# A change to a kernel

A Trainium2 kernel in Tile for eight cores. Each change is traced through the code before it is run; then its result is given, and at the end why.

## The inputs

From the reference program:

~~~python
kernel_name = 'mk_flamingo_gated_d2_seqx_r8_63ba83'
~~~

The reference program's inputs, by name, type and shape, before any split over the cores:

~~~text
x: bfloat16 [64, 64, 128]
ctx_1024: bfloat16 [64, 64, 128]
g_xattn: bfloat16 [2]
g_ffn: bfloat16 [2]
L0_xattn_Wq: bfloat16 [128, 128]
L0_xattn_bq: bfloat16 [128]
L0_xattn_Wk: bfloat16 [128, 128]
L0_xattn_bk: bfloat16 [128]
L0_xattn_Wv: bfloat16 [128, 128]
L0_xattn_bv: bfloat16 [128]
L0_ffn_centroids: bfloat16 [8, 128]
L0_ffn_ln_g: bfloat16 [8, 128]
L0_ffn_ln_b: bfloat16 [8, 128]
L0_ffn_w1: bfloat16 [8, 512, 128]
L0_ffn_b1: bfloat16 [8, 512]
L0_ffn_w2: bfloat16 [8, 128, 512]
L0_ffn_b2: bfloat16 [8, 128]
L1_xattn_Wq: bfloat16 [128, 128]
L1_xattn_bq: bfloat16 [128]
L1_xattn_Wk: bfloat16 [128, 128]
L1_xattn_bk: bfloat16 [128]
L1_xattn_Wv: bfloat16 [128, 128]
L1_xattn_bv: bfloat16 [128]
L1_ffn_wg_red: bfloat16 [16, 128]
L1_ffn_wg: bfloat16 [8, 16]
L1_ffn_w1: bfloat16 [8, 128, 512]
L1_ffn_b1: bfloat16 [8, 512]
L1_ffn_w2: bfloat16 [8, 512, 128]
L1_ffn_b2: bfloat16 [8, 128]
~~~

## The kernel

This version passes the check below.

~~~python
import math
import concourse.bass as bass
from concourse import mybir
ALL = ("core_a", "core_b", "hbm")
F32 = mybir.dt.float32
F16 = mybir.dt.float16
BF = mybir.dt.bfloat16
I32 = mybir.dt.int32
A = mybir.ActivationFunctionType
OP = mybir.AluOpType
AX = mybir.AxisListType
ET = mybir.EngineType
NT, E, C = 4, 8, 128
NS = E * C
EPS = 1e-5
def input_shard_spec():
    return {
        "x": (ALL, None, None),
        "ctx_1024": (ALL, None, None),
        "L0_ffn_w1": (ALL, None, None),
        "L0_ffn_w2": (ALL, None, None),
        "L0_ffn_ln_g": (ALL, None),
        "L0_ffn_ln_b": (ALL, None),
        "L0_ffn_b1": (ALL, None),
        "L1_ffn_w1": (ALL, None, None),
        "L1_ffn_w2": (ALL, None, None),
        "L1_ffn_b1": (ALL, None),
    }
def kernel(tc, ins, outs):
    nc = tc.nc
    v, s, g, pe = nc.vector, nc.scalar, nc.gpsimd, nc.tensor
    out = outs[0]
    with (
        tc.sbuf_pool(name="c", bufs=1) as cp,
        tc.sbuf_pool(name="w", bufs=3) as wp,
        tc.psum_pool(name="pm", bufs=2) as pm,
        tc.psum_pool(name="ph", bufs=3) as ph,
        tc.psum_pool(name="py", bufs=2) as py,
        tc.psum_pool(name="pacc", bufs=1) as pacc,
    ):
        def ct(shape, dt, name):
            return cp.tile(shape, dt, name=name)
        def bank(name):
            return pm.tile([128, 512], F32, name=name, tag="pm")
        def bank2(name):
            return ph.tile([128, 512], F32, name=name, tag="pp")
        tok = lambda ap: ap.rearrange("b s d -> (b s) d").rearrange("(T p j) d -> p T j d", p=128, j=2)
        xb = ct([128, NT, 128], BF, "xb")
        cb = ct([128, NT, 128], BF, "cb")
        w1n = ct([128, 4, 128], BF, "w1n")
        w2n = ct([128, 512], BF, "w2n")
        wqkv = ct([128, 6, 128], BF, "wqkv")
        cols = ct([128, 8], BF, "cols")
        gt = ct([128, 4], BF, "gt")
        bvb = ct([128, 2, 128], BF, "bvb")
        b1r = ct([1, 2, 512], BF, "b1r")
        cen = ct([8, 128], BF, "cen")
        wgr = ct([16, 128], BF, "wgr")
        wg = ct([8, 16], BF, "wg")
        b2b = ct([128, 2, E, 128], BF, "b2b")
        w1o = ct([128, 512], BF, "w1o")
        mine = ct([128, 2, 1024], BF, "mine")
        ident = ct([128, 128], BF, "ident")
        ones = ct([128, 128], BF, "ones")
        U = ct([128, 128], BF, "U")
        Cm = ct([128, 128], BF, "Cm")
        identh = ct([128, 128], F16, "identh")
        iotah = ct([128, NS], F16, "iotah")
        sli = ct([128, E], I32, "sli")
        slot = ct([128, E], F32, "slot")
        fi = ct([128, E], F32, "fi")
        rev = ct([128, NT, E], F32, "rev")
        ec = ct([128, NT, E], BF, "ec")
        eps1 = ct([128, 1], F32, "eps1")
        eps2 = ct([128, 1], F32, "eps2")
        one = ct([128, 1], F32, "one")
        negm = ct([128, 128], BF, "negm")
        posm = ct([128, 128], BF, "posm")
        lnsc = ct([128, 1], F32, "lnsc")
        glb = ct([128, 2], BF, "glb")
        gcol = ct([128, 1], F32, "gcol")
        b1h = ct([1, 2, 512], BF, "b1h")
        tg = ct([128, 4], F32, "tg")
        every = ct([128, 2, E, 1024], BF, "every")
        GT = ct([128, 2, 128], BF, "GT")
        u = ct([128, 2], BF, "u")
        wvT = ct([128, 2, 128], BF, "wvT")
        V = ct([128, 2, 4, 128], BF, "V")
        cT = ct([128, 2, 4, 64], BF, "cT")
        Kt = ct([128, 2, 2, 4, 64], BF, "Kt")
        UC = ct([128, 2, 2, 64], F32, "UC")
        gw = ct([128, 2, 2, E], BF, "gw")
        order = tc.manual_schedule(engines={ET.PE, ET.DVE, ET.Activation, ET.Pool, ET.SP})
        order.__enter__()
        nc.sync.dma_start(out=xb[:].rearrange("p (T j) d -> p T j d", j=2), in_=tok(ins["x"][:, :, :]))
        nc.scalar.dma_start(out=wqkv[:, 0, :], in_=ins["L0_xattn_Wq"][:, :])
        nc.sync.dma_start(out=wqkv[:, 1, :], in_=ins["L0_xattn_Wk"][:, :])
        nc.scalar.dma_start(out=cb[:].rearrange("p (T j) d -> p T j d", j=2), in_=tok(ins["ctx_1024"][:, :, :]))
        s.preload_act_table_set("natural_log_exp_and_others")
        nc.sync.dma_start(out=w1n[:], in_=ins["L0_ffn_w1"][0, :, :].rearrange("(p c) d -> p c d", c=4))
        nc.sync.dma_start(out=w2n[:], in_=ins["L0_ffn_w2"][0, :, :])
        nc.sync.dma_start(out=cols[:, 2:3], in_=ins["L0_ffn_ln_g"][:, :].rearrange("o d -> d o"))
        nc.sync.dma_start(out=wqkv[:, 2, :], in_=ins["L0_xattn_Wv"][:, :])
        nc.sync.dma_start(out=bvb[:, 0, :], in_=ins["L0_xattn_bv"][:].partition_broadcast(128))
        nc.sync.dma_start(out=cen[:], in_=ins["L0_ffn_centroids"][:, :])
        nc.sync.dma_start(out=wg[:], in_=ins["L1_ffn_wg"][:, :])
        nc.sync.dma_start(out=wgr[:], in_=ins["L1_ffn_wg_red"][:, :])
        nc.sync.dma_start(out=b2b[:, 0, :, :], in_=ins["L0_ffn_b2"][:, :].partition_broadcast(128))
        nc.sync.dma_start(out=wqkv[:, 3, :], in_=ins["L1_xattn_Wq"][:, :])
        nc.sync.dma_start(out=wqkv[:, 4, :], in_=ins["L1_xattn_Wk"][:, :])
        nc.sync.dma_start(out=wqkv[:, 5, :], in_=ins["L1_xattn_Wv"][:, :])
        nc.sync.dma_start(out=cols[:, 1:2], in_=ins["L1_xattn_bq"][:].unsqueeze(1))
        nc.sync.dma_start(out=bvb[:, 1, :], in_=ins["L1_xattn_bv"][:].partition_broadcast(128))
        nc.sync.dma_start(out=w1o[:], in_=ins["L1_ffn_w1"][0, :, :])
        nc.sync.dma_start(out=mine[:, 1, 512:1024], in_=ins["L1_ffn_w2"][0, :, :].rearrange("(p c) d -> p (c d)", c=4))
        nc.sync.dma_start(out=b1r[:, 1, :], in_=ins["L1_ffn_b1"][:, :])
        nc.sync.dma_start(out=b2b[:, 1, :, :], in_=ins["L1_ffn_b2"][:, :].partition_broadcast(128))
        v.memset(ones[:], 1.0)
        v.memset(eps1[:], EPS)
        v.memset(eps2[:], EPS * EPS)
        v.memset(one[:], 1.0)
        v.memset(lnsc[:], -0.5 * math.log(128.0))
        v.memset(negm[:], -1.0 / 128)
        v.memset(posm[:], 1.0 / 128)
        g.affine_select(out=ident[:], in_=ones[:], compare_op=OP.is_equal, fill=0.0, base=0, pattern=[[-1, 128]], channel_multiplier=1)
        g.dma_start(out=cols[:, 0:1], in_=ins["L0_xattn_bq"][:].unsqueeze(1))
        g.dma_start(out=cols[:, 3:4], in_=ins["L0_ffn_ln_b"][:, :].rearrange("o d -> d o"))
        g.dma_start(out=b1r[:, 0, :], in_=ins["L0_ffn_b1"][:, :])
        g.dma_start(out=gt[:, 0:2], in_=ins["g_xattn"][:].partition_broadcast(128))
        g.dma_start(out=gt[:, 2:4], in_=ins["g_ffn"][:].partition_broadcast(128))
        g.tensor_scalar(Cm[:], ident[:], -1.0 / 128, None, OP.add)
        g.tensor_tensor(glb[:, 0:1], cols[:, 3:4], cols[:, 2:3], OP.subtract)
        g.tensor_scalar(glb[:, 0:1], glb[:, 0:1], 1.0 / 128, None, OP.mult)
        g.tensor_copy(gcol[:], cols[:, 2:3])
        g.tensor_scalar(b1h[:, 0, :], b1r[:, 0, :], 1.0 / 128, None, OP.mult)
        g.affine_select(out=U[:], in_=ones[:], compare_op=OP.is_gt, fill=0.0, base=0, pattern=[[1, 128]], channel_multiplier=-1)
        g.iota(iotah[:], pattern=[[1, NS]], base=0, channel_multiplier=0, allow_small_or_imprecise_dtypes=True)
        def bank3(name):
            return py.tile([128, 512], F32, name=name, tag="py")
        def transposes(src, mk=None):
            pb = (mk or bank)("pm_t")[:].bitcast(BF)[:, 0:len(src) * 128].rearrange("p (a b) -> p a b", b=128)
            for i, a in enumerate(src):
                pe.transpose(pb[:, i, :], a, ident[:])
            return pb
        def halves(ap):
            return ap.rearrange("p (T j) d -> p j T d", j=2)
        def stats(st, mv, x, ts):
            for t in ts:
                v.bn_stats(st[:, t, :], x[:, t, :])
            for t in ts:
                v.bn_aggr(mv[:, t, :], st[:, t, :])
        def rsq(dst, src, mul, eps, bias=0.0):
            s.activation(dst, src, A.Ln, scale=mul, bias=eps)
            s.activation(dst, dst, A.Exp, scale=-0.5, bias=bias)
        def attn_weights_pe(l, mk):
            pg = mk("pm_g")
            pe.matmul(pg[:, 0:128], lhsT=wqkv[:, 3 * l + 1, :], rhs=wqkv[:, 3 * l, :], start=True, stop=True)
            pe.matmul(pg[:, 128:129], lhsT=wqkv[:, 3 * l + 1, :], rhs=cols[:, l:l + 1], start=True, stop=True)
            return pg
        def attn_weights(l, pg):
            gm = ct([128, 1], F32, f"gm{l}")
            v.reduce_sum(gm[:], pg[:, 0:128], axis=AX.X)
            v.tensor_scalar(gm[:], gm[:], -1.0 / 128, None, OP.mult)
            v.tensor_scalar(GT[:, l, :], pg[:, 0:128], gm[:], None, OP.add)
            v.tensor_copy(u[:, l:l + 1], pg[:, 128:129])
        def key_bias(l, mk, scale):
            pu = mk("pm_u")
            for T in range(2):
                for w in range(4):
                    pe.matmul(pu[32 * w:32 * w + 32, T * 64:T * 64 + 64], lhsT=u[:, l:l + 1].to_broadcast([128, 32]), rhs=cT[:, T, w, :], start=True, stop=True)
            s.activation(UC[:, l, :, :].rearrange("p T k -> p (T k)"), pu[:, 0:128], A.Identity, scale=scale)
        def values_t(l, mk):
            pt = transposes([wqkv[:, 3 * l + 2, :]], mk)
            s.copy(wvT[:, l, :], pt[:, 0, :])
        def values(l, mk):
            pv = mk("pm_v")
            pe.matmul(pv[:].rearrange("p (w d) -> p w d", w=4), lhsT=posm[:], rhs=bvb[:, l, :].unsqueeze(1).to_broadcast([128, 4, 128]), start=True, stop=False, skip_group_check=True)
            for T in range(2):
                for w in range(4):
                    pe.matmul(pv[64 * T:64 * T + 64, w * 128:(w + 1) * 128], lhsT=cT[:, T, w, :], rhs=wvT[:, l, :], start=False, stop=True, skip_group_check=True)
            s.copy(V[:, l, :, :].rearrange("p q d -> p (q d)"), pv[:])
        def scores(l, xT, j, mk):
            S = mk("pm_S")[:, 0:128].rearrange("p (T k) -> p T k", T=2)
            for T in range(2):
                for w in range(4):
                    pe.matmul(S[32 * w:32 * w + 32, T, :], lhsT=xT[:, j, T, 32 * w:32 * w + 32], rhs=Kt[:, l, T, w, :], start=True, stop=True)
            return S
        def nothing():
            pass
        def attend(l, x, S, r, name, fills):
            nm = ct([128, 2, 2], F32, name + "nm")
            Sd = ct([128, 2, 2, 64], F32, name + "Sd")
            Ex = ct([128, 2, 2, 64], BF, name + "E")
            sm = ct([128, 2, 2], F32, name + "sm")
            ETr = ct([128, 2, 128], BF, name + "ET")
            for j in range(2):
                for T in range(2):
                    t = 2 * T + j
                    v.scalar_tensor_tensor(Sd[:, j, T, :], S[j][:, T, :], r[:, t:t + 1], UC[:, l, T, :], OP.mult, OP.add)
                v.reduce_max(nm[:, j, :], Sd[:, j, :, :], axis=AX.X, negate=True)
            fills[0]()
            x2 = ct([128, NT, 128], BF, name + "x")
            x2b = x2
            for j in range(2):
                for T in range(2):
                    s.activation(Ex[:, j, T, :], Sd[:, j, T, :], A.Exp, bias=nm[:, j, T:T + 1], accum_out=sm[:, j, T:T + 1])
                pt = transposes([Ex[:, j, :, :].rearrange("p a b -> p (a b)")])
                s.copy(ETr[:, j, :], pt[:, 0, :])
                fills[1 + j]()
            for j in range(2):
                v.reciprocal(sm[:, j, :], sm[:, j, :])
                v.tensor_scalar(sm[:, j, :], sm[:, j, :], tg[:, l:l + 1], None, OP.mult)
                for T in range(2):
                    t = 2 * T + j
                    pO = (bank3 if j == 0 else bank2)("pO")
                    for w in range(4):
                        pe.matmul(pO[32 * w:32 * w + 32, 0:128],
                                  lhsT=ETr[64 * T:64 * T + 64, j, 32 * w:32 * w + 32],
                                  rhs=V[64 * T:64 * T + 64, l, w, :], start=True, stop=True,
                                  tile_position=(64 * T, 32 * w))
                    v.scalar_tensor_tensor(x2[:, t, :], pO[:, 0:128], sm[:, j, T:T + 1], x[:, t, :], OP.mult, OP.add)
            return x2, x2b
        def turn_half(xT, x_, j, mk):
            pt = transposes([x_[:, 2 * T + j, :] for T in range(2)], mk)
            s.copy(xT[:, j, :, :], pt)
        def share(l):
            with tc.collective(replica_groups=[list(range(8))], shared_outs=[every[:, l, :, :]], sems=1) as cc:
                (recv,) = cc.sems
                cc.remote_dma_broadcast_einops(every[:, l, :, :], mine[:, l, :], remote_sem=recv, repeat="R p f -> S p R f")
                cc.wait_inc(recv, 16, acquire=[every[:, l, :, :]])
        def split_gate(l, pu):
            v.tensor_copy(gw[:, l, 0, :], pu)
            v.tensor_tensor(gw[:, l, 1, :], pu, gw[:, l, 0, :], OP.subtract)
        def logits(l, xT):
            plg = bank("pm_lg")
            for j in range(2):
                for T in range(2):
                    t = 2 * T + j
                    for i in range(2):
                        pe.matmul(plg[:, t * 8:t * 8 + 8], lhsT=xT[:, j, T, :], rhs=gw[:, l, i, :], start=(i == 0), stop=(i == 1))
            return plg[:, 0:32].rearrange("p (t e) -> p t e", e=8)
        def route(lg, name, fill=nothing):
            mx = ct([128, NT], F32, name + "mx")
            v.reduce_max(mx[:], lg, axis=AX.X)
            d = ct([128, NT, E], F32, name + "d")
            v.tensor_tensor(d[:], lg, mx[:].unsqueeze(2).to_broadcast([128, NT, E]), OP.subtract)
            eq = ct([128, NT, E], F32, name + "eq")
            v.scalar_tensor_tensor(eq[:], d[:], 0.0, rev[:], OP.is_equal, OP.mult)
            m2 = ct([128, NT], F32, name + "m2")
            v.reduce_max(m2[:], eq[:], axis=AX.X)
            oh = ct([128, NT, E], BF, name + "oh")
            v.tensor_tensor(oh[:], eq[:], m2[:].unsqueeze(2).to_broadcast([128, NT, E]), OP.is_equal)
            pr = bank("pm_r")
            R = pr[:, 0:32].rearrange("p (t e) -> p t e", e=E)
            pe.matmul(R, lhsT=ones[:], rhs=ec[:], start=True, stop=False, skip_group_check=True)
            pe.matmul(R, lhsT=U[:], rhs=oh[:], start=False, stop=False, skip_group_check=True)
            for t in range(NT - 1):
                pe.matmul(R[:, t + 1:NT, :], lhsT=ones[:], rhs=oh[:, t, :].unsqueeze(1).to_broadcast([128, NT - 1 - t, E]), start=False, stop=(t == 2), skip_group_check=True)
            fill()
            g1 = ct([128, NT, E], F32, name + "g1")
            v.tensor_tensor(g1[:], R, oh[:], OP.mult)
            pos = ct([128, NT], F32, name + "pos")
            v.reduce_sum(pos[:], g1[:], axis=AX.X)
            return d, mx, oh, pos
        def ffn(l, xh, pos, name, func, fills):
            P = ct([128, NT, NS], BF, name + "P")
            xs = ct([128, NS], BF, name + "xs")
            posh = ct([128, NT], F16, name + "posh")
            prow = ct([128, 512], F16, name + "prow")
            PT = ct([128, E, 512], BF, name + "PT")
            ysb = ct([128, E, 128], BF, name + "y")
            def place(e):
                v.tensor_scalar(PT[:, e, :], prow[:], slot[:, e:e + 1], None, OP.is_equal)
            v.tensor_copy(posh[:], pos[:])
            pp = bank3("pm_p")
            for t in range(NT):
                pe.matmul(pp[:, t * 128:(t + 1) * 128], lhsT=posh[:, t:t + 1].to_broadcast([128, 128]), rhs=identh[:], start=True, stop=True)
            s.copy(prow[:], pp[:])
            px = [bank2("px") for _ in range(2)]
            for t in range(NT):
                v.tensor_scalar(P[:, t, :], iotah[:], pos[:, t:t + 1], None, OP.is_equal)
                for i in range(2):
                    pe.matmul(px[i][:], lhsT=xh[:, t, :], rhs=P[:, t, i * 512:i * 512 + 512], start=(t == 0), stop=(t == 3))
            fills.get("gather", nothing)()
            for e in range(4):
                place(e)
            s.activation(xs[:, 0:512], px[0][:], A.Identity, bias=one[:])
            v.tensor_scalar(xs[:, 512:1024], px[1][:], 1.0, None, OP.add)
            acc = pacc.tile([128, 512], F32, name="acc", tag="acc")
            W = every[:, l, :, :]
            hs, ys = {}, {}
            def hidden(e):
                hp = ph.tile([128, 4, 128], F32, name="pp", tag="pp")
                for c in range(4):
                    pe.matmul(hp[:, c, :], lhsT=W[:, e, c * 128:(c + 1) * 128], rhs=xs[:, e * C:(e + 1) * C], start=True, stop=True)
                hs[e] = wp.tile([128, 4, 128], BF, name="h", tag="h")
                s.activation(hs[e][:], hp[:], func)
            def down(e):
                q = e // 2
                if e % 2 == 0:
                    ys[q] = bank3("y")
                for c in range(4):
                    pe.matmul(ys[q][:, (e % 2) * 128:(e % 2) * 128 + 128], lhsT=hs[e][:, c, :], rhs=W[:, e, 512 + c * 128:512 + (c + 1) * 128], start=(c == 0), stop=(c == 3))
                if e % 2 == 1:
                    v.tensor_tensor(ysb[:, 2 * q:2 * q + 2, :], ys[q][:, 0:256].rearrange("p (a d) -> p a d", a=2), b2b[:, l, 2 * q:2 * q + 2, :], OP.add)
            def scatter(q):
                for t in (0, 2, 1, 3):
                    for e in (2 * q, 2 * q + 1):
                        pe.matmul(acc[:, t * 128:(t + 1) * 128], lhsT=PT[:, e, t * 128:(t + 1) * 128], rhs=ysb[:, e, :], start=(e == 0 and t == 0), stop=(e == 7), skip_group_check=True)
            hidden(0)
            hidden(1)
            hidden(2)
            for e in range(E):
                if e < 4:
                    place(4 + e)
                down(e)
                fills.get(e, nothing)()
                if e + 3 < E:
                    hidden(e + 3)
                if e % 2 == 0 and e > 1:
                    scatter(e // 2 - 1)
            fills.get("last", nothing)()
            scatter(3)
            return acc
        def normalised(x, mv, r, name):
            nb = ct([128, NT], F32, name + "nb")
            g.tensor_scalar(nb[:], mv[:, :, 0], -1.0, None, OP.mult)
            g.tensor_tensor(nb[:], nb[:], r[:], OP.mult)
            xh = ct([128, NT, 128], BF, name + "xh")
            for t in range(NT):
                s.activation(xh[:, t, :], x[:, t, :], A.Identity, scale=r[:, t:t + 1], bias=nb[:, t:t + 1])
            return xh
        st = ct([128, NT, 6], F32, "st")
        mv0 = ct([128, NT, 2], F32, "mv0")
        for t in range(NT):
            v.bn_stats(st[:, t, :], xb[:, t, :])
        x0T = ct([128, 2, 2, 128], BF, "x0T")
        turn_half(x0T, xb, 0, bank)
        turn_half(x0T, xb, 1, bank)
        pg = attn_weights_pe(0, bank2)
        attn_weights(0, pg)
        pts = [transposes([cb[:, 2 * T + j, :] for j in range(2)], mk) for T, mk in ((0, bank3), (1, bank2))]
        for T in range(2):
            (s.copy if T else v.tensor_copy)(cT[:, T, :, :].rearrange("p w (j i) -> p j w i", j=2), pts[T].rearrange("p j (w i) -> p j w i", w=4))
        for t in range(NT):
            v.bn_aggr(mv0[:, t, :], st[:, t, :])
        for T, mk in ((0, bank3), (1, bank2)):
            pk = mk("pm_k")
            pe.matmul(pk[:, 0:256], lhsT=GT[:, 0, :], rhs=cT[:, T, :, :].rearrange("p w k -> p (w k)"), start=True, stop=True)
            (s.copy if T else v.tensor_copy)(Kt[:, 0, T, :, :].rearrange("p w k -> p (w k)"), pk[:, 0:256])
        r0 = ct([128, NT], F32, "r0")
        rsq(r0[:], mv0[:, :, 1], 1.0, eps1[:], lnsc[:])
        key_bias(0, bank2, 128 ** -0.5)
        S = [scores(0, x0T, j, bank) for j in range(2)]
        values_t(0, bank2)
        w1raw = ct([128, 512], BF, "w1raw")
        w2v = w2n[:].rearrange("p (f c) -> p c f", c=4)
        cenT = ct([128, 8], BF, "cenT")
        values(0, bank2)
        pt1 = transposes([w1n[:, c, :] for c in range(4)], bank2)
        pt2 = transposes([w2v[:, c, :] for c in range(4)], bank2)
        pc1 = bank2("pm_c")
        pe.transpose(pc1[:].bitcast(BF)[:, 0:8], cen[:], ident[0:8, 0:8])
        def fill00():
            v.tensor_copy(cenT[:], pc1[:].bitcast(BF)[:, 0:8])
            s.activation(tg[:], gt[:], A.Exp, scale=2.0)
        def fill01():
            s.copy(w1raw[:], pt1.rearrange("p c f -> p (c f)"))
            v.tensor_scalar(tg[:], tg[:], 1.0, None, OP.add)
            v.reciprocal(tg[:], tg[:])
            v.tensor_scalar(tg[:], tg[:], -2.0, 1.0, OP.mult, OP.add)
        def fill02():
            s.copy(mine[:, 0, 512:1024].rearrange("p (c f) -> p c f", c=4), pt2)
            pc2 = bank("pm_c")
            pe.matmul(pc2[:, 0:8], lhsT=Cm[:], rhs=cenT[:], start=True, stop=True)
            split_gate(0, pc2[:, 0:8])
        x1, x1b = attend(0, xb, S, r0, "a0", (fill00, fill01, fill02))
        pd = bank3("pm_d")
        pe.matmul(pd[:], lhsT=glb[:, 0:1].to_broadcast([128, 128]), rhs=w1raw[:], start=True, stop=False)
        pe.matmul(pd[:].rearrange("p (c f) -> p c f", c=4), lhsT=ones[0:1, :], rhs=b1h[:, 0, :].rearrange("o (f c) -> o c f", c=4), start=False, stop=True)
        v.scalar_tensor_tensor(mine[:, 0, 0:512], w1raw[:], gcol[:], pd[:], OP.mult, OP.add)
        g.iota(sli[:], pattern=[[C, E]], base=0, channel_multiplier=1)
        g.tensor_copy(slot[:], sli[:])
        g.tensor_copy(fi[:], iotah[:, 0:E])
        g.tensor_scalar(rev[:], fi[:].unsqueeze(1).to_broadcast([128, NT, E]), -1.0, 8.0, OP.mult, OP.add)
        g.tensor_copy(ec[:], fi[:].unsqueeze(1).to_broadcast([128, NT, E]))
        g.tensor_copy(identh[:], ident[:])
        wgf = ct([8, 16], F32, "wgf")
        sq = ct([8, 16], F32, "sq")
        nrm = ct([8, 1], F32, "nrm")
        wgu = ct([8, 16], BF, "wgu")
        wguT = ct([16, 8], BF, "wguT")
        gu = ct([128, 2, 8], BF, "gu")
        g.tensor_copy(wgf[:], wg[:])
        g.tensor_tensor(sq[:], wgf[:], wgf[:], OP.mult)
        x1T = ct([128, 2, 2, 128], BF, "x1T")
        turn_half(x1T, x1b, 0, bank)
        turn_half(x1T, x1b, 1, bank)
        mv = ct([128, NT, 2], F32, "f0mv")
        stats(st, mv, x1, (0, 2, 1, 3))
        r1 = ct([128, NT], F32, "f0r1")
        r2 = ct([128, NT], F32, "f0r2")
        lg = logits(0, x1T)
        v.reduce_sum(nrm[:], sq[:], axis=AX.X)
        rsq(r2[:], mv[:, :, 1], 1.0 + EPS, eps2[:])
        xh = normalised(x1, mv, r2, "f0")
        rsq(r1[:], mv[:, :, 1], 1.0, eps1[:])
        v.tensor_scalar(nrm[:], nrm[:], 1e-8, None, OP.max)
        s.activation(nrm[:], nrm[:], A.Ln)
        s.activation(nrm[:], nrm[:], A.Exp, scale=-0.5)
        d, mx, oh, pos = route(lg, "f0")
        al = ct([128, NT], F32, "al")
        r1g = ct([128, NT], F32, "r1g")
        base = ct([128, NT, 128], F32, "base")
        g.tensor_scalar(r1g[:], r1[:], tg[:, 2:3], None, OP.mult)
        g.tensor_tensor(al[:], mx[:], r1[:], OP.mult)
        share(0)
        for t in range(NT):
            g.tensor_scalar(base[:, t, :], x1[:, t, :], mv[:, t, 0:1], r1g[:, t:t + 1], OP.subtract, OP.mult)
        g.tensor_tensor(base[:], base[:], x1[:], OP.add)
        g.tensor_scalar(b1h[:, 1, :], b1r[:, 1, :], 1.0 / 128, None, OP.mult)
        L = {}
        def gather_fill():
            L["pd"] = bank("pm_d")
            pe.matmul(L["pd"][:], lhsT=negm[:], rhs=w1o[:], start=True, stop=False)
            pe.matmul(L["pd"][:], lhsT=ones[0:1, :], rhs=b1h[:, 1, :], start=False, stop=True)
            L["pg"] = attn_weights_pe(1, bank)
            s.activation(al[:], al[:], A.Exp, scale=-1.0)
        def f0():
            v.tensor_scalar(wgu[:], wgf[:], nrm[:], None, OP.mult)
            v.tensor_scalar(al[:], al[:], 1.0, None, OP.add)
        def f1():
            pd1 = L["pd"]
            v.tensor_tensor(mine[:, 1, 0:512].rearrange("p (c f) -> p c f", c=4), w1o[:].rearrange("p (f c) -> p c f", c=4), pd1[:].rearrange("p (f c) -> p c f", c=4), OP.add)
        def f3():
            attn_weights(1, L["pg"])
            L["pc"] = bank("pm_c")
            pe.transpose(L["pc"][:].bitcast(BF)[0:16, 0:8], wgu[:], ident[0:8, 0:8])
            v.tensor_copy(wguT[:], L["pc"][:].bitcast(BF)[0:16, 0:8])
        def f5():
            L["pu"] = bank("pm_c")
            pe.matmul(L["pu"][:, 0:8], lhsT=wgr[:], rhs=wguT[:], start=True, stop=True)
            v.tensor_copy(gu[:, 0, :], L["pu"][:, 0:8])
            v.tensor_tensor(gu[:, 1, :], L["pu"][:, 0:8], gu[:, 0, :], OP.subtract)
            v.reciprocal(al[:], al[:])
            v.tensor_scalar(al[:], al[:], tg[:, 2:3], None, OP.mult)
        def last():
            pk = bank("pm_k")
            pe.matmul(pk[:], lhsT=GT[:, 1, :], rhs=cT[:].rearrange("p T w k -> p (T w k)"), start=True, stop=True)
            s.copy(Kt[:, 1, :, :, :].rearrange("p T w k -> p (T w k)"), pk[:])
            key_bias(1, bank2, 1.0)
            values_t(1, bank2)
        acc = ffn(0, xh, pos, "f0", A.Relu, {"gather": gather_fill, 0: f0, 1: f1, 3: f3, 5: f5, "last": last})
        pu = bank("pm_c")
        for i in range(2):
            pe.matmul(pu[:, 0:8], lhsT=Cm[:], rhs=gu[:, i, :], start=(i == 0), stop=(i == 1))
        split_gate(1, pu[:, 0:8])
        share(1)
        values(1, bank2)
        x2 = ct([128, NT, 128], BF, "x2")
        x2b = x2
        x2T = ct([128, 2, 2, 128], BF, "x2T")
        mv = ct([128, NT, 2], F32, "a1mv")
        ra = ct([128, NT], F32, "a1r")
        tj = lambda ap, j: ap.rearrange("p (T j) -> p j T", j=2)[:, j, :]
        S = []
        for j in range(2):
            for T in range(2):
                t = 2 * T + j
                v.scalar_tensor_tensor(x2[:, t, :], acc[:, t * 128:(t + 1) * 128], al[:, t:t + 1], base[:, t, :], OP.mult, OP.add)
            stats(st, mv, x2, (j, 2 + j))
            turn_half(x2T, x2b, j, bank)
            rsq(tj(ra[:], j), tj(mv[:, :, 1], j), 1.0, eps1[:])
            S.append(scores(1, x2T, j, bank2))
        x3, x3b = attend(1, x2, S, ra, "a1", (nothing,) * 3)
        x3T = ct([128, 2, 2, 128], BF, "x3T")
        turn_half(x3T, x3b, 0, bank)
        turn_half(x3T, x3b, 1, bank)
        mv = ct([128, NT, 2], F32, "f1mv")
        stats(st, mv, x3, (0, 2, 1, 3))
        r1 = ct([128, NT], F32, "f1r1")
        rsq(r1[:], mv[:, :, 1], 1.0, eps1[:])
        lg = logits(1, x3T)
        xh = normalised(x3, mv, r1, "f1")
        d, mx, oh, pos = route(lg, "f1")
        sc = ct([128, NT], F32, "sc")
        ex = ct([128, NT, E], F32, "ex")
        g.tensor_tensor(ex[:], d[:], r1[:].unsqueeze(2).to_broadcast([128, NT, E]), OP.mult)
        s.activation(ex[:], ex[:], A.Exp)
        s.preload_act_table_set("gelu_and_others")
        def f0():
            v.reduce_sum(sc[:], ex[:], axis=AX.X)
        def f1():
            v.reciprocal(sc[:], sc[:])
            v.tensor_scalar(sc[:], sc[:], tg[:, 3:4], None, OP.mult)
        acc = ffn(1, xh, pos, "f1", A.Gelu, {0: f0, 1: f1})
        xo = ct([128, NT, 128], BF, "xo")
        allx = ct([128, 2, 8, 256], BF, "allx")
        ov = out[:, :, :].rearrange("b s d -> (b s) d").rearrange("(r T p j) d -> p T r j d", p=128, T=2, j=2)
        for t in range(NT):
            v.scalar_tensor_tensor(xo[:, t, :], acc[:, t * 128:(t + 1) * 128], sc[:, t:t + 1], x3[:, t, :], OP.mult, OP.add)
        with tc.collective(replica_groups=[list(range(8))], shared_outs=[allx[:]], sems=2) as cc:
            for T in range(2):
                cc.remote_dma_broadcast_einops(allx[:, T, :, :], xo[:, 2 * T:2 * T + 2, :].rearrange("p j d -> p (j d)"), remote_sem=cc.sems[T], repeat="R p f -> S p R f")
            for T in range(2):
                cc.wait_inc(cc.sems[T], 16, acquire=[allx[:, T, :, :]])
        for T in range(2):
            for r in range(0, 8, 4):
                (nc.sync if r == 0 else nc.scalar).dma_start(out=ov[:, T, r:r + 4, :, :], in_=allx[:, T, r:r + 4, :].rearrange("p r (j d) -> p r j d", j=2))
        order.__exit__(None, None, None)
~~~

## The check

Each version is built for the chip and then run in the instruction-level simulator with its race detector on. The run must end, and the outputs must be finite and agree with the reference within bounds. A version can fail by a data race, a semaphore race, a deadlock, NaN or inf, wrong values, a read of memory that it has not written, or a refusal by the build. The simulator fills memory that was never written with NaN and refuses most reads of bytes that still belong to an earlier tile. Tile gives a tile its slot at its first write; tiles of one tag take their slots in the order in which the code first writes them, while other ready work may be reordered; a deadlock over slots is found when the kernel is built.

## Change 1, to the kernel above

~~~diff
--- before.py
+++ after.py
@@ -79,7 +79,6 @@
         lnsc = ct([128, 1], F32, "lnsc")
         glb = ct([128, 2], BF, "glb")
         gcol = ct([128, 1], F32, "gcol")
-        b1h = ct([1, 2, 512], BF, "b1h")
         tg = ct([128, 4], F32, "tg")
         every = ct([128, 2, E, 1024], BF, "every")
         GT = ct([128, 2, 128], BF, "GT")
@@ -132,7 +131,6 @@
         g.tensor_tensor(glb[:, 0:1], cols[:, 3:4], cols[:, 2:3], OP.subtract)
         g.tensor_scalar(glb[:, 0:1], glb[:, 0:1], 1.0 / 128, None, OP.mult)
         g.tensor_copy(gcol[:], cols[:, 2:3])
-        g.tensor_scalar(b1h[:, 0, :], b1r[:, 0, :], 1.0 / 128, None, OP.mult)
         g.affine_select(out=U[:], in_=ones[:], compare_op=OP.is_gt, fill=0.0, base=0, pattern=[[1, 128]], channel_multiplier=-1)
         g.iota(iotah[:], pattern=[[1, NS]], base=0, channel_multiplier=0, allow_small_or_imprecise_dtypes=True)
         def bank3(name):
@@ -170,14 +168,15 @@
                     pe.matmul(pu[32 * w:32 * w + 32, T * 64:T * 64 + 64], lhsT=u[:, l:l + 1].to_broadcast([128, 32]), rhs=cT[:, T, w, :], start=True, stop=True)
             s.activation(UC[:, l, :, :].rearrange("p T k -> p (T k)"), pu[:, 0:128], A.Identity, scale=scale)
         def values_t(l, mk):
-            pt = transposes([wqkv[:, 3 * l + 2, :]], mk)
-            s.copy(wvT[:, l, :], pt[:, 0, :])
+            return transposes([wqkv[:, 3 * l + 2, :]], mk)
         def values(l, mk):
             pv = mk("pm_v")
             pe.matmul(pv[:].rearrange("p (w d) -> p w d", w=4), lhsT=posm[:], rhs=bvb[:, l, :].unsqueeze(1).to_broadcast([128, 4, 128]), start=True, stop=False, skip_group_check=True)
             for T in range(2):
                 for w in range(4):
                     pe.matmul(pv[64 * T:64 * T + 64, w * 128:(w + 1) * 128], lhsT=cT[:, T, w, :], rhs=wvT[:, l, :], start=False, stop=True, skip_group_check=True)
+            return pv
+        def values_copy(l, pv):
             s.copy(V[:, l, :, :].rearrange("p q d -> p (q d)"), pv[:])
         def scores(l, xT, j, mk):
             S = mk("pm_S")[:, 0:128].rearrange("p (T k) -> p T k", T=2)
@@ -187,29 +186,33 @@
             return S
         def nothing():
             pass
+        def warm(n):
+            heat = pacc.tile([128, 512], F32, name="heat", tag="acc")
+            for _ in range(n):
+                pe.matmul(heat[:, 0:128], lhsT=ident[:], rhs=ident[:], start=True, stop=True)
         def attend(l, x, S, r, name, fills):
             nm = ct([128, 2, 2], F32, name + "nm")
             Sd = ct([128, 2, 2, 64], F32, name + "Sd")
             Ex = ct([128, 2, 2, 64], BF, name + "E")
             sm = ct([128, 2, 2], F32, name + "sm")
             ETr = ct([128, 2, 128], BF, name + "ET")
+            x2 = ct([128, NT, 128], BF, name + "x")
             for j in range(2):
                 for T in range(2):
                     t = 2 * T + j
                     v.scalar_tensor_tensor(Sd[:, j, T, :], S[j][:, T, :], r[:, t:t + 1], UC[:, l, T, :], OP.mult, OP.add)
                 v.reduce_max(nm[:, j, :], Sd[:, j, :, :], axis=AX.X, negate=True)
-            fills[0]()
-            x2 = ct([128, NT, 128], BF, name + "x")
-            x2b = x2
             for j in range(2):
                 for T in range(2):
-                    s.activation(Ex[:, j, T, :], Sd[:, j, T, :], A.Exp, bias=nm[:, j, T:T + 1], accum_out=sm[:, j, T:T + 1])
+                    s.activation(Ex[:, j, T, :], Sd[:, j, T, :], A.Exp, bias=nm[:, j, T:T + 1])
+                fills[j]()
                 pt = transposes([Ex[:, j, :, :].rearrange("p a b -> p (a b)")])
-                s.copy(ETr[:, j, :], pt[:, 0, :])
-                fills[1 + j]()
+                v.tensor_copy(ETr[:, j, :], pt[:, 0, :])
+                fills[2 + j]()
+            v.reduce_sum(sm[:], Ex[:], axis=AX.X)
+            v.reciprocal(sm[:], sm[:])
+            v.tensor_scalar(sm[:], sm[:], tg[:, l:l + 1], None, OP.mult)
             for j in range(2):
-                v.reciprocal(sm[:, j, :], sm[:, j, :])
-                v.tensor_scalar(sm[:, j, :], sm[:, j, :], tg[:, l:l + 1], None, OP.mult)
                 for T in range(2):
                     t = 2 * T + j
                     pO = (bank3 if j == 0 else bank2)("pO")
@@ -219,7 +222,7 @@
                                   rhs=V[64 * T:64 * T + 64, l, w, :], start=True, stop=True,
                                   tile_position=(64 * T, 32 * w))
                     v.scalar_tensor_tensor(x2[:, t, :], pO[:, 0:128], sm[:, j, T:T + 1], x[:, t, :], OP.mult, OP.add)
-            return x2, x2b
+            return x2
         def turn_half(xT, x_, j, mk):
             pt = transposes([x_[:, 2 * T + j, :] for T in range(2)], mk)
             s.copy(xT[:, j, :, :], pt)
@@ -233,6 +236,7 @@
             v.tensor_tensor(gw[:, l, 1, :], pu, gw[:, l, 0, :], OP.subtract)
         def logits(l, xT):
             plg = bank("pm_lg")
+            warm(3)
             for j in range(2):
                 for T in range(2):
                     t = 2 * T + j
@@ -248,6 +252,7 @@
             v.scalar_tensor_tensor(eq[:], d[:], 0.0, rev[:], OP.is_equal, OP.mult)
             m2 = ct([128, NT], F32, name + "m2")
             v.reduce_max(m2[:], eq[:], axis=AX.X)
+            warm(16)
             oh = ct([128, NT, E], BF, name + "oh")
             v.tensor_tensor(oh[:], eq[:], m2[:].unsqueeze(2).to_broadcast([128, NT, E]), OP.is_equal)
             pr = bank("pm_r")
@@ -271,6 +276,7 @@
             ysb = ct([128, E, 128], BF, name + "y")
             def place(e):
                 v.tensor_scalar(PT[:, e, :], prow[:], slot[:, e:e + 1], None, OP.is_equal)
+            warm(6)
             v.tensor_copy(posh[:], pos[:])
             pp = bank3("pm_p")
             for t in range(NT):
@@ -282,10 +288,13 @@
                 for i in range(2):
                     pe.matmul(px[i][:], lhsT=xh[:, t, :], rhs=P[:, t, i * 512:i * 512 + 512], start=(t == 0), stop=(t == 3))
             fills.get("gather", nothing)()
-            for e in range(4):
+            for e in range(2):
                 place(e)
-            s.activation(xs[:, 0:512], px[0][:], A.Identity, bias=one[:])
+            for i in range(2):
+                s.activation(xs[:, i * 256:i * 256 + 256], px[0][:, i * 256:i * 256 + 256], A.Identity, bias=one[:])
             v.tensor_scalar(xs[:, 512:1024], px[1][:], 1.0, None, OP.add)
+            place(2)
+            place(3)
             acc = pacc.tile([128, 512], F32, name="acc", tag="acc")
             W = every[:, l, :, :]
             hs, ys = {}, {}
@@ -324,8 +333,7 @@
             return acc
         def normalised(x, mv, r, name):
             nb = ct([128, NT], F32, name + "nb")
-            g.tensor_scalar(nb[:], mv[:, :, 0], -1.0, None, OP.mult)
-            g.tensor_tensor(nb[:], nb[:], r[:], OP.mult)
+            v.scalar_tensor_tensor(nb[:], mv[:, :, 0], -1.0, r[:], OP.mult, OP.mult)
             xh = ct([128, NT, 128], BF, name + "xh")
             for t in range(NT):
                 s.activation(xh[:, t, :], x[:, t, :], A.Identity, scale=r[:, t:t + 1], bias=nb[:, t:t + 1])
@@ -339,46 +347,46 @@
         turn_half(x0T, xb, 1, bank)
         pg = attn_weights_pe(0, bank2)
         attn_weights(0, pg)
+        for t in range(NT):
+            v.bn_aggr(mv0[:, t, :], st[:, t, :])
         pts = [transposes([cb[:, 2 * T + j, :] for j in range(2)], mk) for T, mk in ((0, bank3), (1, bank2))]
         for T in range(2):
             (s.copy if T else v.tensor_copy)(cT[:, T, :, :].rearrange("p w (j i) -> p j w i", j=2), pts[T].rearrange("p j (w i) -> p j w i", w=4))
-        for t in range(NT):
-            v.bn_aggr(mv0[:, t, :], st[:, t, :])
+        r0 = ct([128, NT], F32, "r0")
+        rsq(r0[:], mv0[:, :, 1], 1.0, eps1[:], lnsc[:])
+        pt1 = transposes([w1n[:, c, :] for c in range(4)], bank)
         for T, mk in ((0, bank3), (1, bank2)):
             pk = mk("pm_k")
             pe.matmul(pk[:, 0:256], lhsT=GT[:, 0, :], rhs=cT[:, T, :, :].rearrange("p w k -> p (w k)"), start=True, stop=True)
             (s.copy if T else v.tensor_copy)(Kt[:, 0, T, :, :].rearrange("p w k -> p (w k)"), pk[:, 0:256])
-        r0 = ct([128, NT], F32, "r0")
-        rsq(r0[:], mv0[:, :, 1], 1.0, eps1[:], lnsc[:])
         key_bias(0, bank2, 128 ** -0.5)
-        S = [scores(0, x0T, j, bank) for j in range(2)]
-        values_t(0, bank2)
+        ptv = values_t(0, bank2)
+        S = [scores(0, x0T, j, mk) for j, mk in ((0, bank3), (1, bank))]
+        s.copy(wvT[:, 0, :], ptv[:, 0, :])
         w1raw = ct([128, 512], BF, "w1raw")
         w2v = w2n[:].rearrange("p (f c) -> p c f", c=4)
         cenT = ct([128, 8], BF, "cenT")
-        values(0, bank2)
-        pt1 = transposes([w1n[:, c, :] for c in range(4)], bank2)
+        s.copy(w1raw[:], pt1.rearrange("p c f -> p (c f)"))
+        pv = values(0, bank2)
         pt2 = transposes([w2v[:, c, :] for c in range(4)], bank2)
-        pc1 = bank2("pm_c")
-        pe.transpose(pc1[:].bitcast(BF)[:, 0:8], cen[:], ident[0:8, 0:8])
+        pd = bank3("pm_d")
+        pe.matmul(pd[:], lhsT=glb[:, 0:1].to_broadcast([128, 128]), rhs=w1raw[:], start=True, stop=False)
+        pe.matmul(pd[:].rearrange("p (c f) -> p c f", c=4), lhsT=posm[0:1, :], rhs=b1r[:, 0, :].rearrange("o (f c) -> o c f", c=4), start=False, stop=True)
         def fill00():
-            v.tensor_copy(cenT[:], pc1[:].bitcast(BF)[:, 0:8])
+            values_copy(0, pv)
+        def fill01():
             s.activation(tg[:], gt[:], A.Exp, scale=2.0)
-        def fill01():
-            s.copy(w1raw[:], pt1.rearrange("p c f -> p (c f)"))
+            s.copy(mine[:, 0, 512:1024].rearrange("p (c f) -> p c f", c=4), pt2)
+        def fill02():
+            v.scalar_tensor_tensor(mine[:, 0, 0:512], w1raw[:], gcol[:], pd[:], OP.mult, OP.add)
+        def fill03():
             v.tensor_scalar(tg[:], tg[:], 1.0, None, OP.add)
             v.reciprocal(tg[:], tg[:])
             v.tensor_scalar(tg[:], tg[:], -2.0, 1.0, OP.mult, OP.add)
-        def fill02():
-            s.copy(mine[:, 0, 512:1024].rearrange("p (c f) -> p c f", c=4), pt2)
-            pc2 = bank("pm_c")
-            pe.matmul(pc2[:, 0:8], lhsT=Cm[:], rhs=cenT[:], start=True, stop=True)
-            split_gate(0, pc2[:, 0:8])
-        x1, x1b = attend(0, xb, S, r0, "a0", (fill00, fill01, fill02))
-        pd = bank3("pm_d")
-        pe.matmul(pd[:], lhsT=glb[:, 0:1].to_broadcast([128, 128]), rhs=w1raw[:], start=True, stop=False)
-        pe.matmul(pd[:].rearrange("p (c f) -> p c f", c=4), lhsT=ones[0:1, :], rhs=b1h[:, 0, :].rearrange("o (f c) -> o c f", c=4), start=False, stop=True)
-        v.scalar_tensor_tensor(mine[:, 0, 0:512], w1raw[:], gcol[:], pd[:], OP.mult, OP.add)
+        x1 = x1b = attend(0, xb, S, r0, "a0", (fill00, fill01, fill02, fill03))
+        pc1 = bank("pm_c")
+        pe.transpose(pc1[:].bitcast(BF)[:, 0:8], cen[:], ident[0:8, 0:8])
+        s.copy(cenT[:], pc1[:].bitcast(BF)[:, 0:8])
         g.iota(sli[:], pattern=[[C, E]], base=0, channel_multiplier=1)
         g.tensor_copy(slot[:], sli[:])
         g.tensor_copy(fi[:], iotah[:, 0:E])
@@ -393,6 +401,7 @@
         gu = ct([128, 2, 8], BF, "gu")
         g.tensor_copy(wgf[:], wg[:])
         g.tensor_tensor(sq[:], wgf[:], wgf[:], OP.mult)
+        share(0)
         x1T = ct([128, 2, 2, 128], BF, "x1T")
         turn_half(x1T, x1b, 0, bank)
         turn_half(x1T, x1b, 1, bank)
@@ -400,31 +409,33 @@
         stats(st, mv, x1, (0, 2, 1, 3))
         r1 = ct([128, NT], F32, "f0r1")
         r2 = ct([128, NT], F32, "f0r2")
+        pc2 = bank3("pm_c")
+        pe.matmul(pc2[:, 0:8], lhsT=Cm[:], rhs=cenT[:], start=True, stop=True)
+        split_gate(0, pc2[:, 0:8])
         lg = logits(0, x1T)
         v.reduce_sum(nrm[:], sq[:], axis=AX.X)
         rsq(r2[:], mv[:, :, 1], 1.0 + EPS, eps2[:])
+        v.tensor_scalar(nrm[:], nrm[:], 1e-8, None, OP.max)
         xh = normalised(x1, mv, r2, "f0")
         rsq(r1[:], mv[:, :, 1], 1.0, eps1[:])
-        v.tensor_scalar(nrm[:], nrm[:], 1e-8, None, OP.max)
         s.activation(nrm[:], nrm[:], A.Ln)
         s.activation(nrm[:], nrm[:], A.Exp, scale=-0.5)
         d, mx, oh, pos = route(lg, "f0")
         al = ct([128, NT], F32, "al")
         r1g = ct([128, NT], F32, "r1g")
         base = ct([128, NT, 128], F32, "base")
-        g.tensor_scalar(r1g[:], r1[:], tg[:, 2:3], None, OP.mult)
-        g.tensor_tensor(al[:], mx[:], r1[:], OP.mult)
-        share(0)
-        for t in range(NT):
-            g.tensor_scalar(base[:, t, :], x1[:, t, :], mv[:, t, 0:1], r1g[:, t:t + 1], OP.subtract, OP.mult)
-        g.tensor_tensor(base[:], base[:], x1[:], OP.add)
-        g.tensor_scalar(b1h[:, 1, :], b1r[:, 1, :], 1.0 / 128, None, OP.mult)
+        mvf0 = mv
         L = {}
         def gather_fill():
             L["pd"] = bank("pm_d")
             pe.matmul(L["pd"][:], lhsT=negm[:], rhs=w1o[:], start=True, stop=False)
-            pe.matmul(L["pd"][:], lhsT=ones[0:1, :], rhs=b1h[:, 1, :], start=False, stop=True)
+            pe.matmul(L["pd"][:], lhsT=posm[0:1, :], rhs=b1r[:, 1, :], start=False, stop=True)
             L["pg"] = attn_weights_pe(1, bank)
+            v.tensor_scalar(r1g[:], r1[:], tg[:, 2:3], None, OP.mult)
+            v.tensor_tensor(al[:], mx[:], r1[:], OP.mult)
+            for t in range(NT):
+                g.tensor_scalar(base[:, t, :], x1[:, t, :], mvf0[:, t, 0:1], r1g[:, t:t + 1], OP.subtract, OP.mult)
+            g.tensor_tensor(base[:], base[:], x1[:], OP.add)
             s.activation(al[:], al[:], A.Exp, scale=-1.0)
         def f0():
             v.tensor_scalar(wgu[:], wgf[:], nrm[:], None, OP.mult)
@@ -449,14 +460,15 @@
             pe.matmul(pk[:], lhsT=GT[:, 1, :], rhs=cT[:].rearrange("p T w k -> p (T w k)"), start=True, stop=True)
             s.copy(Kt[:, 1, :, :, :].rearrange("p T w k -> p (T w k)"), pk[:])
             key_bias(1, bank2, 1.0)
-            values_t(1, bank2)
+            ptv = values_t(1, bank2)
+            s.copy(wvT[:, 1, :], ptv[:, 0, :])
         acc = ffn(0, xh, pos, "f0", A.Relu, {"gather": gather_fill, 0: f0, 1: f1, 3: f3, 5: f5, "last": last})
         pu = bank("pm_c")
         for i in range(2):
             pe.matmul(pu[:, 0:8], lhsT=Cm[:], rhs=gu[:, i, :], start=(i == 0), stop=(i == 1))
         split_gate(1, pu[:, 0:8])
         share(1)
-        values(1, bank2)
+        pv1 = values(1, bank2)
         x2 = ct([128, NT, 128], BF, "x2")
         x2b = x2
         x2T = ct([128, 2, 2, 128], BF, "x2T")
@@ -472,7 +484,7 @@
             turn_half(x2T, x2b, j, bank)
             rsq(tj(ra[:], j), tj(mv[:, :, 1], j), 1.0, eps1[:])
             S.append(scores(1, x2T, j, bank2))
-        x3, x3b = attend(1, x2, S, ra, "a1", (nothing,) * 3)
+        x3 = x3b = attend(1, x2, S, ra, "a1", (lambda: values_copy(1, pv1), nothing, nothing, nothing))
         x3T = ct([128, 2, 2, 128], BF, "x3T")
         turn_half(x3T, x3b, 0, bank)
         turn_half(x3T, x3b, 1, bank)
~~~

### Trace

1. Hunks in order.
 - `b1h` and its Pool scaling go. Two matmuls will read `b1r` with `posm` instead.
 - `values_t` returns its bank. `values` returns `pv`, and the copy into `V` becomes `values_copy`.
 - `warm(n)` is new: PE matmuls into a `heat` tile of tag `acc` (pacc, one slot), never read.
 - `attend`: `accum_out` goes and one `reduce_sum` over `Ex` makes `sm`. There are four fills, and `ETr` is copied by DVE.
 - `warm(3)`, `warm(16)` and `warm(6)` go into `logits`, `route` and `ffn`. `xs[:, 0:512]` is written in two halves, and places 2 and 3 move later.
 - `normalised`: `nb` moves from Pool to DVE.
 - Layer 0 prologue: `pt1` moves to pm, the scores to py and pm, `pd` ahead of `attend`, and `pc1`/`pc2` after it.
 - `share(0)` moves ahead of `x1T`. `r1g`, `al` and `base` move into `gather_fill`, the first two to DVE.
 - Layer 1: the `V` copy becomes a fill of `attend`.

2. New names and removed tile. `b1h` had three uses: the Pool scale of row 0, the one of row 1, and the two bias matmuls. The diff removes or rewrites all of them. The new operand pair is `lhsT=posm[0:1, :]`, `rhs=b1r[:, 0, :]`: one partition each, starting at partition 0, bf16. `posm` is set by `v.memset(posm[:], 1.0 / 128)`, a power of two and so exact in bf16. Thus ones·(b1/128) and (1/128)·b1 give the same sum. `b1r` rows come from the g and sync DMAs near the top. The operands are legal and written.

3. Is there a slot cycle in the prologue, given that the engines run in written order? Numbering first writes per tag:
 - pm: #1, #2 `x0T` turns; #3 `pt1`; #4 S[1].
 - pp (3 slots): #1 `pg`, #2 cb T=1, #3 `pk` T=1, #4 key bias, #5 `ptv`, #6 `pv`, #7 `pt2`.
 - py: #1 cb T=0, #2 `pk` T=0, #3 S[0], #4 `pd`.

 pm#3 needs the first `x0T` copy and pm#4 the second, both on ACT before anything that depends on these writes. pp#4 needs `attn_weights` on DVE; pp#5 needs the `cT` T=1 copy. pp#6 needs the `Kt` T=1 copy and also `wvT`, whose copy `s.copy(wvT[:, 0, :], ptv[:, 0, :])` is written before it. pp#7 needs the `UC` activation. py#3 needs the DVE `cT` copy; py#4 needs the DVE `Kt` copy and `w1raw`, copied on ACT from `pt1`. ACT order is `cT`, `r0`, `Kt`, `UC`, `wvT`, `w1raw`; each waits only on an earlier PE write. No loop forms here.

4. `attend(0)`. DVE reads S[0] and S[1] first, freeing py#3 and pm#4.
 - Trip j=0: `fills[0]` is fill00, the ACT copy `pv`→`V`. The Ex transpose is pm#5, after pm#3, already freed by the `w1raw` copy. `fills[2]` is fill02, where DVE reads `pd` and frees py#4.
 - Trip j=1: `fills[1]` is fill01, the `tg` Exp and the `pt2` copy. The transpose is pm#6, after pm#4. `fills[3]` is fill03, finishing `tg` on DVE.

 Could `tg` be read before it is made? fill01 comes before fill03, and `v.tensor_scalar(sm[:], sm[:], tg[:, l:l + 1], ...)` follows both on DVE, with Tile supplying the ACT-to-DVE wait.

 The pO tiles are py#5 (py#3 free), py#6 (`pd` free), pp#8 (after `ptv`) and pp#9 (after `pv`, freed by fill00). `V` is written before the pO matmuls. All four fills land where their consumers need them.

5. Is `sm` right without `accum_out`? `Ex` is [128,2,2,64] and axis X removes 64, giving [128,2,2], the shape of `sm`. All four blocks of `Ex` are written by then. The sum takes the bf16-rounded weights, the same ones the matmul uses, into an fp32 output, so it is no low-precision accumulation. The difference is rounding size.

6. After `attend(0)`: `pc1` is pm#7, after pm#5, freed by DVE's `ETr` copy; ACT copies `cenT`. The `x1T` turns are pm#8 (after pm#6) and pm#9 (after `pc1`). `pc2` is py#7, after py#5, read by DVE. It needs `cenT`, written above under that name. `split_gate(0, ...)` then writes `gw[:, 0]` ahead of `logits`.

7. The moved `share(0)`: are both halves of `mine[:, 0, :]` complete? Columns 512:1024 come from fill01 and 0:512 from fill02, both inside `attend(0)`, before the call. `every[:, 0]` has no earlier user. If the wait occupies Pool, what stands behind it? `slot`, `rev`, `ec`, `identh`, `wgf` and `sq` are all written ahead of it. `nb`, `r1g` and `al` are now on DVE; only `base` follows, first read after `ffn(0)`. Which queue holds the wait is not printed, but no peer's send depends on work behind that wait.

8. The `heat` tiles. Layer 0 order in tag `acc`: three heats, then `acc`. A heat has only PE accessors, so its slot frees when PE finishes. In `ffn`, `warm(6)` precedes the first `scatter`, and no warm occurs while `acc` is live. In layer 1, `warm(3)` must wait for layer 0's `acc`; its readers are the four `x2` DVE ops, which precede `attend(1)` and so cannot depend on that matmul.

 Could leftover written-bits spoil `acc`? Its first matmul has `start=(e == 0 and t == 0)`. The Trainium skill's PSUM page says `first_mm` clears the bits of the whole bank in the quadrants written, here all four, so the other columns overwrite and then add. Heat operands are `ident`, written at the top.

9. `logits`, `route`, `ffn(0)`. `plg` is pm#10 and `pr` pm#11; `gather_fill` takes pm#12 after `plg` (read by `mx` and `d`) and pm#13 after `pr` (read by `g1`). `pp` is py#8. The px tiles pp#10 and pp#11 follow `pt2` and pp#8.

 DVE order: `posh`, four P, `r1g`, `al`, place 0 and 1, `xs` upper, place 2 and 3. ACT order: `prow`, Exp of `al`, `xs` halves. Exp needs DVE's `al`, which needs only `r1` (ACT, earlier), `mx` and `tg`. Places need `prow`, earlier on ACT. No crossed wait appears.

 The `xs` halves are 0:256 and 256:512, and DVE writes 512:1024: full coverage before `hidden(0)`, (1) and (2), at pp#12 to #14, which need pp#9, px[0] and px[1] freed.

 Place e exists before `scatter`: 0–3 before the loop, 4+e within it. `mvf0` pins layer 0's `mv`; `r1` and `mx` still hold layer 0's tiles when the fill is called.

10. `normalised`: ACT makes `r2`, DVE makes `nb` from `mv[:, :, 0]`·(-1)·r, and ACT makes `xh`. The DVE work before `nb` does not need `xh`. All operands are in SBUF.

11. Layer 1: hidden(7) is pp#19, key bias #20, `ptv` #21, `pv1` #22, S #23 and #24. S[0] needs the `UC` activation, S[1] the `wvT` copy; `pv1` simply stays in its slot. The next pp tile is pO at j=1, after `values_copy(1, pv1)` in `fills[0]`. `pv1` needs `wvT` layer 1, copied in `last`. `V` precedes its use. The tuple has four entries, matching indices 0 to 3.

12. Weighing. No fault was met. The riskiest new access is `pv1` held in the three-slot tag across both layer 1 scores; it closes at `lambda: values_copy(1, pv1)`, ahead of the pO that needs its slot. The shared `acc` tag closes at the `start` flag of `scatter`. A small remainder lies in rounding that could flip a routing choice, and in builder handling of a tile never read. The forecast is a pass.

Verdict before the run: it passes the check (chance of passing: 90 in 100).

### Result

The version passed the check.

## Why change 1 passed

A near version deadlocked:

~~~text
concourse.bass_interp.DeadlockException: Deadlock detected!
Tile acc_524 (needed by I-588, InstMatmult from kernel.py::318) is waiting for a slot of tag 'acc' (without tag= or offset=, a tile's tag is its name) of pool 'pacc' (bufs=1); all of that tag's slots are held by heat_200.
If the tiles on a line above must be live at the same time, raise bufs= for their tag or give some of them another tag.
Core 0, ins I-589, InstMatmult from kernel.py::318 deadlocked waiting for instruction I-588, InstMatmult from kernel.py::318 to start in instruction I-589
[cut]
~~~

From that version to this one:

~~~diff
--- before.py
+++ after.py
@@ -187,6 +187,6 @@
         def nothing():
             pass
-        heat = pacc.tile([128, 512], F32, name="heat", tag="acc")
         def warm(n):
+            heat = pacc.tile([128, 512], F32, name="heat", tag="acc")
             for _ in range(n):
                 pe.matmul(heat[:, 0:128], lhsT=ident[:], rhs=ident[:], start=True, stop=True)
@@ -425,7 +425,5 @@
         r1g = ct([128, NT], F32, "r1g")
         base = ct([128, NT, 128], F32, "base")
-        for t in range(NT):
-            g.tensor_scalar(base[:, t, :], x1[:, t, :], mv[:, t, 0:1], r1g[:, t:t + 1], OP.subtract, OP.mult)
-        g.tensor_tensor(base[:], base[:], x1[:], OP.add)
+        mvf0 = mv
         L = {}
         def gather_fill():
@@ -436,4 +434,7 @@
             v.tensor_scalar(r1g[:], r1[:], tg[:, 2:3], None, OP.mult)
             v.tensor_tensor(al[:], mx[:], r1[:], OP.mult)
+            for t in range(NT):
+                g.tensor_scalar(base[:, t, :], x1[:, t, :], mvf0[:, t, 0:1], r1g[:, t:t + 1], OP.subtract, OP.mult)
+            g.tensor_tensor(base[:], base[:], x1[:], OP.add)
             s.activation(al[:], al[:], A.Exp, scale=-1.0)
         def f0():
~~~

The easiest place to break was the single `pacc` slot of tag `acc`, which `heat` and the accumulator share. The line that keeps it right is `heat = pacc.tile([128, 512], F32, name="heat", tag="acc")` inside `warm(n)`: each call makes its own tile, which ends with that call's matmuls.

In layer 0, `warm(3)`, `warm(16)` and `warm(6)` are finished before the first `scatter` writes `acc`. Layer 1's `warm(3)` takes the slot only after the four DVE reads of `acc` that make `x2`, and those need nothing from it.

The near version made one `heat` above `def warm(n)`. Its users then run on into layer 1, and PE follows the written order, so `acc` waits for matmuls that stand behind it. The message names this: `acc_524`, needed by I-588, waits for the slot, "all of that tag's slots are held by heat_200"; I-589 waits for I-588 to start.

The rule of one slot held by a live tile comes from the message; the lifetimes come from the code. The other hunks of that diff mend a second fault, which the message does not report: the near version computed `base` from `r1g` ahead of the `gather_fill` call that writes `r1g`.

`pv1` in its three-slot tag, and `share(0)` moved earlier, also hold.

On a chip. No chip run of this version is shown, and a pass in the simulator leaves that open.

The trace in hindsight. The forecast was right; step 8 decided it, though step 12 ranks `pv1` first.

- Step 2, "three uses": four, two Pool scales and two matmuls.
- Step 3, "each waits only on an earlier PE write": `r0` waits on `mv0` from DVE.
- Step 7, "no peer's send depends on work behind that wait": not true of the output broadcast, since `base` feeds `x2` and so `xo`. Nor does "only `base` follows" hold: layer 1's `ex` is a later Pool op too. Its open doubt is moot: the default `cc.wait_inc` executes nothing and holds no engine.
- Step 9, "needs only `r1` (ACT, earlier), `mx` and `tg`": `al` reads `mx` and `r1`; `tg` feeds `r1g`.
- Step 12, the `acc` tag "closes at the `start` flag": that settles the bits; the slot closes at the per-call `heat`.

The pass settles the rounding doubt for these inputs.

To carry over. When scratch matmuls borrow a one-slot tag under a manual order, check that each scratch tile's last use stands before the next owner's first write; a tile made once and used on both sides of that owner deadlocks.
